# A change to a kernel

A Trainium2 kernel in raw Bass for eight cores. Each change is traced through the code before it is run; then its result is given, and at the end why.

## The inputs

From the reference program:

~~~python
kernel_name = 'mk_hybrid_d1_jaxref_r8_ad1b65'
~~~

The reference program's inputs, by name, type and shape, before any split over the cores:

~~~text
L0_attn_a_x: float32 [4, 1024, 128]
L0_attn_a_w_qkv: float32 [384, 128]
L0_attn_a_b_qkv: float32 [384]
L0_attn_a_w_o: float32 [128, 128]
L0_attn_a_b_o: float32 [128]
L0_attn_b_Wq: float32 [128, 128]
L0_attn_b_bq: float32 [128]
L0_attn_b_Wk: float32 [128, 128]
L0_attn_b_bk: float32 [128]
L0_attn_b_Wv: float32 [128, 128]
L0_attn_b_bv: float32 [128]
L0_attn_b_Wo: float32 [128, 128]
L0_attn_b_bo: float32 [128]
L0_ffn_Wg: float32 [8, 128]
L0_ffn_W1: float32 [8, 352, 128]
L0_ffn_W2: float32 [8, 352, 128]
L0_ffn_W3: float32 [8, 128, 352]
~~~

## The kernel

This version passes the check below. Parts that the changes do not touch are left out, as marked.

~~~python
from contextlib import ExitStack
import concourse.bass as bass
from concourse import mybir
F32 = mybir.dt.float32
F32R = mybir.dt.float32r
I32 = mybir.dt.int32
U32 = mybir.dt.uint32
ALU = mybir.AluOpType
ACT = mybir.ActivationFunctionType
AX_X = mybir.AxisListType.X
CORES = 8
P = 128
B, N, D = 4, 1024, 128
# ... lines 14 to 16 left out
E, HID, TOP = 8, 352, 2
# ... lines 18 to 21 left out
CT = 4
CHUNK = CT * P
HID_PARTS = -(-HID // P)
HID_PAD = HID_PARTS * P
ROUND = 1.5 * 2.0 ** 30
assert P == 128
def slots(tiles):
    return TOP * tiles + E - 1
MAX_SLOTS = slots(TILES)
EVEN_SLOTS = MAX_SLOTS + MAX_SLOTS % 2
HID_RING = 3
GH = 4
GROUPS = NB // GH
STRIP = P // GH
# ... lines 36 to 42 left out
    def sb(self, name, shape, dt=F32):
        return self.ctx.enter_context(self.nc.sbuf_tensor(name, shape, dt))
    def sem(self, name):
        return self.ctx.enter_context(self.nc.semaphore(name))
PACKS = {
    "pack_first": (("ident", (P,)), ("wkv_a", (2 * D,)), ("bkv_a", (2 * D,))),
    "pack_fold": (("wq_a", (D,)), ("wo_a", (D,)), ("bq_a", (P,)), ("bo_a", (D,)), ("head_mask", (P,))),
    "pack_r": (("wg", (E,)), ("iota", (E,)), ("before", (P,)), ("ones", (P,)), ("minus_iota", (P,)), ("slot_code", (EVEN_SLOTS,)),
# ... lines 51 to 54 left out
def size(shape):
    n = 1
    for count in shape:
        n *= count
    return n
class Pack:
# ... lines 61 to 63 left out
    def __getitem__(self, name):
        at = 0
        for other, shape in PACKS[self.name]:
            if other == name:
                part = self.all[:, at:at + size(shape)]
# ... lines 69 to 73 left out
            at += size(shape)
        raise KeyError(name)
class Steps:
    def __init__(self, eng, sem):
        self.eng, self.sem, self.n = eng, sem, 0
    def did(self, ins):
        ins.then_inc(self.sem, 1)
        self.n += 1
        return self.n
    def wait(self, n):
        self.eng.wait_ge(self.sem, n)
# ... lines 85 to 87 left out
    def sb(self, name, shape, dt=F32):
        return self.ctx.enter_context(self.nc.sbuf_tensor(f"{self.tag}_{name}", shape, dt))
    def psum(self, name, shape):
        return self.ctx.enter_context(self.nc.psum_tensor(f"{self.tag}_{name}", shape, F32))
    def sem(self, name):
        return self.c.sem(f"{self.tag}_{name}")
def keep_warm(nc, dst, src, count):
    for _ in range(count):
        nc.tensor.matmul(dst, src[:, 0:P], src, start=True, stop=True)
class Norm:
# ... lines 98 to 108 left out
    def sums(self, own, tiles):
        for t in tiles:
            own.did(self.nc.vector.bn_stats(self.stats[:, t, :], self.c.x[:, t, :]))
    def variances(self, own, tiles):
        nc = self.nc
        own.wait(own.n)
        for t in tiles:
            done = own.did(nc.vector.bn_aggr(self.moments[:, t, :], self.stats[:, t, :]))
        own.wait(done)
        at = slice(tiles[0], tiles[-1] + 1)
        nc.vector.tensor_scalar(self.std[:, at], self.moments[:, at, 1], EPS, None, ALU.add).then_inc(self.var_ready, 1)
    def root_by_pool(self, pool, tiles, count):
        at = slice(tiles[0], tiles[-1] + 1)
        pool.wait_ge(self.var_ready, count)
        self.nc.gpsimd.tensor_tensor(self.std[:, at], self.std[:, at], self.c.minus_half[:, at], ALU.pow).then_inc(self.std_ready, 1)
    def root(self, act, tiles, count):
        at = slice(tiles[0], tiles[-1] + 1)
        act.wait_ge(self.var_ready, count)
        self.nc.scalar.activation(self.std[:, at], self.std[:, at], ACT.Sqrt).then_inc(self.std_ready, 1)
    def invert(self, dve, own, tiles, count):
        at = slice(tiles[0], tiles[-1] + 1)
        dve.wait_ge(self.std_ready, count)
        if self.by_pool:
            return
        own.wait(own.did(self.nc.vector.reciprocal(self.std[:, at], self.std[:, at])))
    def invert_for_scalar(self, dve, own, tiles, count, ready):
        at = slice(tiles[0], tiles[-1] + 1)
        self.invert(dve, own, tiles, count)
        self.nc.vector.scalar_tensor_tensor(out=self.shift[:, at], in0=self.moments[:, at, 0], scalar=-1.0, in1=self.std[:, at],
                                            op0=ALU.mult, op1=ALU.mult).then_inc(ready, 1)
# ... lines 139 to 141 left out
    def apply(self, dst, t):
        return self.nc.vector.tensor_scalar(dst, self.c.x[:, t, :], self.moments[:, t, 0:1], self.std[:, t:t + 1],
                                            ALU.subtract, ALU.mult)
class Padded:
    BY_VECTOR, BY_SCALAR = (0, 1), (2, 3)
    def __init__(self, nc, c, ctx):
        self.nc, self.c = nc, c
        def sb(name, shape, dt=F32):
            return ctx.enter_context(nc.sbuf_tensor(name, shape, dt))
        self.k_pad = [[sb(f"k_pad{u}_{h}", [P, N], F32R) for h in range(GH)] for u in range(2)]
        self.v_all = sb("v_all", [P, TILES, NB, STRIP])
        self.hid = [sb(f"hid{u}", [P, HID_PAD]) for u in range(HID_RING)]
    def zero(self, done):
        for hid in self.hid:
            self.nc.gpsimd.memset(hid[:, HID:], 0.0).then_inc(done, 1)
        for pads in self.k_pad:
            for pad in pads:
                self.nc.gpsimd.memset(pad[:].bitcast(F32), 0.0).then_inc(done, 1)
        half = TILES // 2
        for a in (0, half):
            self.nc.gpsimd.memset(self.v_all[:, a:a + half], 0.0).then_inc(done, 1)
def attention_a(nc, c, io, padded, norm, next_norm):
    HALVES = ((0, CT), (CT, TILES))
    with ExitStack() as ctx:
# ... lines 166 to 170 left out
        xnt = s.sb("xnt", [P, N])
# ... lines 172 to 176 left out
        warm = s.sb("warm", [P, CHUNK])
        rooted = s.sb("rooted", [P, 1])
        p_t = [s.psum(f"p_t{u}", [P, CHUNK]) for u in range(2)]
        p_kv = [s.psum(f"p_kv{n}", [P, 512]) for n in range(2)]
        p_fold = s.psum("p_fold", [P, 4, D])
        p_y = [s.psum(f"p_y{u}", [P, CT, D]) for u in range(2)]
# ... lines 183 to 188 left out
        xt_ready = s.sem("xt_ready")
# ... lines 190 to 199 left out
        y_ready = s.sem("y_ready")
# ... lines 201 to 207 left out
        def _(sp):
# ... lines 209 to 212 left out
            sp.dma_start(c.pack_r.all[:], io["pack_r"]).then_inc(later_in, 16)
            for e in range(0, E, E // 4):
                at = slice(e, e + E // 4)
                sp.dma_start(c.w_in[:, at], io["w_in"][:, at]).then_inc(later_in, 16)
            for e in range(0, E, E // 2):
                at = slice(e, e + E // 2)
                sp.dma_start(c.w_out[:, at], io["w_out"][:, at]).then_inc(later_in, 16)
# ... lines 220 to 226 left out
        def _(act):
            act.wait_ge(warmed, 1)
            nc.scalar.activation(rooted[:], warm[:, 0:1], ACT.Sqrt)
            for u, (lo, hi) in enumerate(HALVES):
                norm.root(act, range(lo, hi), u + 1)
            for u, (lo, hi) in enumerate(HALVES):
                act.wait_ge(xt_ready, u + 1)
                nc.scalar.activation(xnt[:, lo * P:hi * P], p_t[u][:], ACT.Copy).then_inc(xnt_ready, 1)
            act.wait_ge(vkwo_ready, 1)
            nc.scalar.activation(vk_wo[:], p_fold[:, 1], ACT.Copy).then_inc(vkwo_copied, 1)
            act.wait_ge(fold_ready, 1)
            nc.scalar.activation(fold[:], p_fold[:, 2], ACT.Copy).then_inc(fold_copied, 1)
# ... lines 239 to 244 left out
        def _(dve):
            own = Steps(dve, own_step)
            nc.vector.memset(warm[:], 1.0).then_inc(warmed, 1)
            for u, (lo, hi) in enumerate(HALVES):
                dve.wait_ge(x_in[u], 16)
                norm.statistics(own, range(lo, hi))
            for u, (lo, hi) in enumerate(HALVES):
                norm.invert(dve, own, range(lo, hi), u + 1)
                for t in range(lo, hi):
                    last = norm.apply(xn[:, t, :], t)
                last.then_inc(xn_ready, 1)
            dve.wait_ge(first_here, 16)
            for n in range(TILES):
                dve.wait_ge(kv_ready, n + 1)
                if n >= 4:
                    dve.wait_ge(vk_ready, n - 3)
                nc.vector.tensor_tensor(kv[n % 4][:], p_kv[n % 2][:, 0:2 * D], bkv, ALU.add).then_inc(kv_copied, 1)
            dve.wait_ge(fold_here, 16)
            dve.wait_ge(vk_ready, TILES)
            nc.vector.tensor_tensor(vk[:], p_fold[:, 0], mask, ALU.mult).then_inc(vk_masked, 1)
            dve.wait_ge(fold_copied, 1)
            nc.vector.tensor_tensor(bias[:], p_fold[:, 3], bo, ALU.add).then_inc(biased, 1)
            dve.wait_ge(biased, 1)
            for u, (lo, hi) in enumerate(HALVES):
                own.did(nc.vector.tensor_tensor(c.x[:, lo:hi, :], c.x[:, lo:hi, :],
                                                bias[:].unsqueeze(1).broadcast_to([P, CT, D]), ALU.add))
            for u, (lo, hi) in enumerate(HALVES):
                dve.wait_ge(y_ready, u + 1)
                own.wait(own.n)
                nc.vector.tensor_tensor(c.x[:, lo:hi, :], c.x[:, lo:hi, :], p_y[u][:], ALU.add).then_inc(x_done, 1)
                if u:
                    next_norm.invert_for_scalar(dve, own, range(0, CT), 1, next_inverted)
                dve.wait_ge(x_done, u + 1)
                next_norm.statistics(own, range(lo, hi))
        @block.tensor
        def _(pe):
            def vk_of(n):
                pe.wait_ge(kv_copied, n + 1)
                nc.tensor.matmul(p_fold[:, 0], kv[n % 4][:, D:2 * D], kv[n % 4][:, 0:D],
                                 start=n == 0, stop=n == TILES - 1).then_inc(vk_ready, 1)
            pe.wait_ge(warmed, 1)
            keep_warm(nc, p_y[0][:].rearrange("p t d -> p (t d)"), warm[:], WARM_FIRST)
            pe.wait_ge(first_here, 16)
            for u, (lo, hi) in enumerate(HALVES):
                pe.wait_ge(xn_ready, u + 1)
                for t in range(lo, hi):
                    last = nc.tensor.transpose(p_t[u][:, (t - lo) * P:(t - lo + 1) * P], xn[:, t, :], c.ident)
                last.then_inc(xt_ready, 1)
            for n in range(TILES):
                pe.wait_ge(xnt_ready, n // CT + 1)
                if n >= 2:
                    pe.wait_ge(kv_copied, n - 1)
                nc.tensor.matmul(p_kv[n % 2][:, 0:2 * D], xnt[:, n * P:(n + 1) * P], wkv,
                                 start=True, stop=True).then_inc(kv_ready, 1)
                if n >= 1:
                    vk_of(n - 1)
            vk_of(TILES - 1)
            pe.wait_ge(fold_here, 16)
            pe.wait_ge(vk_masked, 1)
            nc.tensor.matmul(p_fold[:, 1], vk[:], wo, start=True, stop=True).then_inc(vkwo_ready, 1)
            pe.wait_ge(vkwo_copied, 1)
            nc.tensor.matmul(p_fold[:, 2], wq, vk_wo[:], start=True, stop=True)
            nc.tensor.matmul(p_fold[:, 3], bq, vk_wo[:], start=True, stop=True).then_inc(fold_ready, 1)
            pe.wait_ge(fold_copied, 1)
            for u, (lo, hi) in enumerate(HALVES):
                for t in range(lo, hi):
                    last = nc.tensor.matmul(p_y[u][:, t - lo, :], xnt[:, t * P:(t + 1) * P], fold[:], start=True, stop=True)
                last.then_inc(y_ready, 1)
            keep_warm(nc, p_t[0][:], xnt[:, 0:CHUNK], WARM_LAST)
def feed_forward(nc, c, padded, tag, T, norm, next_norm=None, out=None):
    S = slots(T)
    ROWS = TOP * T * P
    HALF = T // 2
    HALVES = ((0, HALF), (HALF, T))
# ... lines 319 to 325 stand in the diff
        first = T == TILES
        rows = c.pack_r["rows1" if first else "rows2"]
        spare = c.pack_r["spare"][:, 0:S + S % 2]
        x_rows, y_rows = c.x_rows[0:T * P, :], c.y_rows
        x_table = x_rows.rearrange("(p t) d -> p t d", t=T)
        y_table = y_rows[0:ROWS, :].rearrange("(k p t) d -> p k t d", k=TOP, t=T)
        xnt = s.sb("xnt", [P, T * P])
        best = s.sb("best", [P, T, 8])
# ... lines 334 to 340 stand in the diff
        bases = s.sb("bases", [P, E + 1])
        place_of = s.sb("place_of", [P, T, E])
        placed = s.sb("placed", [P, T, TOP, E])
        place = s.sb("place", [P, T, TOP])
        code = s.sb("code", [P, T, TOP])
        minus_low = s.sb("minus_low", [P, T, TOP])
        unused = s.sb("unused", [P, CODES])
        in_slot = s.sb("in_slot", [P, ITEMS, CODES])
        slot_value = s.sb("slot_value", [P, ITEMS, CODES], F32R)
        at_row = s.sb("at_row", [P, ITEMS, P], F32R)
        y_index = s.sb("y_index", [P, CODES], I32)
        x_index = s.sb("x_index", [P, CODES], I32)
        ended = s.sb("ended", [1, S, E - 1])
# ... lines 354 to 368 stand in the diff
        xnt_copied = sem("xnt_copied")
        scores_ready = sem("scores_ready")
        consts_ready = sem("consts_ready")
        chosen_ready = sem("chosen_ready")
        rank_ready = sem("rank_ready")
        item_ready = sem("item_ready")
        table_ready = sem("table_ready")
        index_ready = sem("index_ready")
# ... lines 377 to 390 stand in the diff
        y_here = [sem(f"y_here{u}") for u in range(2)]
# ... lines 392 to 397 stand in the diff
            for u, (lo, hi) in enumerate(HALVES):
                if u:
                    sp.wait_ge(xn_ready, HALF)
                sp.dma_start(x_table[:, lo:hi], c.xn[:, lo:hi, :]).then_inc(x_stored, 16)
            sp.wait_ge(scattered, 16 * S)
            for u, (lo, hi) in enumerate(HALVES):
                sp.dma_start(y_in[u][:], y_table[:, :, lo:hi, :]).then_inc(y_here[u], 16)
            if out is not None:
                for u, (lo, hi) in enumerate(HALVES):
                    sp.wait_ge(x_added, (u + 1) * HALF)
                    sp.dma_start(out[:, lo:hi, :], c.x[:, lo:hi, :]).then_inc(stored, 16)
                sp.wait_ge(stored, 32)
        @block.gpsimd
        def _(pool):
            def gather(j):
                nc.gpsimd.indirect_dma_start(x_slot[:, j, :], None, x_rows,
                                             bass.IndirectOffsetOnAxis(ap=x_index[:, j:j + 1].bitcast(U32), axis=0)).then_inc(gathered[j % len(gathered)], 16)
            def scatter(j):
                pool.wait_ge(y_copied, j + 1)
                nc.gpsimd.indirect_dma_start(y_rows, bass.IndirectOffsetOnAxis(ap=y_index[:, j:j + 1].bitcast(U32), axis=0),
                                             y_slot[:, j, :], None).then_inc(scattered, 16)
            pool.wait_ge(x_stored, 32)
            pool.wait_ge(index_ready, 1)
            for j in range(AHEAD):
                gather(j)
            for j in range(S):
                if j + AHEAD < S:
                    gather(j + AHEAD)
                scatter(j)
        @block.scalar
        def _(act):
            nc.scalar.activation(before[:], c.pack_r["before"], ACT.Copy).then_inc(consts_ready, 1)
            nc.scalar.activation(ones[:], c.pack_r["ones"], ACT.Copy).then_inc(consts_ready, 1)
            for u, (lo, hi) in enumerate(HALVES):
# ... lines 432 to 454 stand in the diff
                    next_norm.root(act, range(lo, hi), u + 1)
                    if u == 0:
                        for t in range(lo, hi):
                            if t == lo:
                                act.wait_ge(next_shifted, 1)
                            next_norm.apply_by_scalar(c.xn[:, t, :], t)
        @block.vector
        def _(dve):
            own = Steps(dve, own_step)
            def then(ins):
# ... lines 465 to 470 stand in the diff
            for u, (lo, hi) in enumerate(HALVES):
                score = p_score[u][:, 0:HALF * E].rearrange("p (t e) -> p t e", t=HALF)
                dve.wait_ge(scores_ready, u + 1)
                for t in range(lo, hi):
                    last = own.did(nc.vector.max(best[:, t, :], score[:, t - lo, :]))
                own.wait(last)
                for t in range(lo, hi):
                    own.did(nc.vector.max_index(best_at[:, t, :], best[:, t, :], score[:, t - lo, :]))
            own.wait(own.n)
# ... lines 480 to 488 stand in the diff
            then(nc.vector.tensor_tensor(placed[:], onehot[:], place_of[:].unsqueeze(2).broadcast_to([P, T, TOP, E]), ALU.mult))
            then(nc.vector.tensor_reduce(place[:], placed[:], axis=AX_X, op=ALU.add))
            then(nc.vector.tensor_scalar(code[:], place[:], -(P - 1) / 2.0, ROUND, ALU.add, ALU.add))
            then(nc.vector.scalar_tensor_tensor(out=minus_low[:], in0=code[:], scalar=-ROUND, in1=place[:], op0=ALU.add, op1=ALU.subtract))
            items = code[:].rearrange("p t k -> p (t k)")
            then(nc.vector.tensor_tensor(in_slot[:], c.pack_r["slot_code"][:, 0:CODES].unsqueeze(1).broadcast_to([P, ITEMS, CODES]),
                                         items.unsqueeze(2).broadcast_to([P, ITEMS, CODES]), ALU.is_equal))
            own.did(nc.vector.tensor_tensor(
# ... lines 497 to 504 stand in the diff
            nc.vector.tensor_scalar(x_index[:], y_index[:], T * P - 1, None, ALU.bitwise_and).then_inc(index_ready, 1)
            then(nc.vector.tensor_tensor(ended[:], bases[0:1, 1:E].unsqueeze(1).broadcast_to([1, S, E - 1]),
# ... lines 507 to 523 stand in the diff
                    if k:
                        own.wait(own.n)
                    for t in range(lo, hi):
                        done = nc.vector.scalar_tensor_tensor(out=c.x[:, t, :], in0=y_in[u][:, k, t - lo, :], scalar=best[:, t, k:k + 1],
                                                              in1=c.x[:, t, :], op0=ALU.mult, op1=ALU.add)
                        if k:
                            done.then_inc(x_added, 1)
                        else:
                            own.did(done)
                if next_norm is not None:
                    if u:
                        next_norm.invert_for_scalar(dve, own, range(0, HALF), 1, next_shifted)
                    dve.wait_ge(x_added, (u + 1) * HALF)
                    next_norm.statistics(own, range(lo, hi))
# ... lines 538 to 544 stand in the diff
                        pe.wait_ge(xn_ready, t - lo + 1)
                    last = nc.tensor.transpose(p_xnt[u][:, (t - lo) * P:(t - lo + 1) * P], c.xn[:, t, :], c.ident)
                last.then_inc(xnt_ready, 1)
            for u, (lo, hi) in enumerate(HALVES):
                pe.wait_ge(xnt_copied, u + 1)
                for t in range(lo, hi):
                    last = nc.tensor.matmul(p_score[u][:, (t - lo) * E:(t - lo + 1) * E], xnt[:, t * P:(t + 1) * P], c.pack_r["wg"],
                                            start=True, stop=True)
                last.then_inc(scores_ready, 1)
# ... lines 554 to 604 stand in the diff
    UT = 2
    UQ = UT * P
    UNITS = GROUPS * OWN_TILES // UT
    HALF = N // 2
    PAIR = HALF // UQ
    PAIRS = TILES // PAIR
    SLOTS = GH * PAIRS
    LEAD = 7
    TWICE_AT = (1, 3, 5, 7, 9, 11)
    RING = 3
    O_COPY_AT, O_T_AT, O_AT = 2, 4, 5
    PASS_1 = {(0, i): [LEAD + i] for i in range(SLOTS - LEAD + 1)}
    behind = SLOTS + 1
    for step in range(1, UNITS):
        for i in range(SLOTS):
            through = min(behind + 1 + int(i in TWICE_AT), step * SLOTS + i + 1 + LEAD, UNITS * SLOTS)
            PASS_1[step, i] = list(range(behind, through))
            behind = through
    MAX_AT = [next(i for i in range(SLOTS) if (step + 1) * SLOTS - 1 in PASS_1[step, i]) for step in range(UNITS)]
    MAX_T_AT = [at + (1 if step == 0 else 3) for step, at in enumerate(MAX_AT)]
    ADD_MAX_AT = [at + (1 if step == 0 else 4) for step, at in enumerate(MAX_AT)]
    OUT_T_AT, OUT_COPY_AT, OUT_AT, OUT_ADD_AT = 8, 9, 11, 12
    assert UT * GH * 2 == SLOTS and RING * 2 < 8
    with ExitStack() as ctx:
        s = Stage(nc, c, ctx, tag)
        sem = s.sem
        whole = [s.sb(f"whole{u}", [P, HALF]) for u in range(2)]
        xn = c.xn
        xnt = [s.sb(f"xnt{u}", [P, HALF]) for u in range(2)]
        q_st = [s.sb(f"q_st{g}", [P, OWN], F32R) for g in range(GROUPS)]
        k_st = [s.sb(f"k_st{u}", [P, N], F32R) for u in range(2)]
        k_pad, v_all = padded.k_pad, padded.v_all
        low = [s.sb(f"low{n}", [P, HALF], F32R) for n in range(2)]
        bias = s.sb("bias", [P, D])
        row_max = [s.sb(f"row_max{u}", [P, UT, GH, 2]) for u in range(2)]
        unit_max = s.sb("unit_max", [P, UT, GH])
        neg_max = [s.sb(f"neg_max{u}", [P, UT, GH, STRIP]) for u in range(2)]
        prob = [s.sb(f"prob{n}", [P, PAIR, UQ]) for n in range(2 * GH)]
        o_t = [s.sb(f"o_t{u}", [P, UQ]) for u in range(2)]
        inv_den = s.sb("inv_den", [P, UT, GH])
        o_nat = s.sb("o_nat", [P, OWN_TILES, D])
        o_nat_t = [s.sb(f"o_nat_t{u}", [P, UQ]) for u in range(2)]
        bank = [s.psum(f"bank{n}", [P, HALF]) for n in range(8)]
        p_s, p_e, p_o, p_m = bank[0:RING], bank[RING:2 * RING], bank[6], bank[7]
        exp_warm = s.sb("exp_warm", [P, 1])
        WARM_LAST = 2
        LAST_UNIT = (UNITS - 1) * SLOTS
        E_LAST = [p_e[(LAST_UNIT + n) % RING] for n in range(RING)] + [p_s[1], p_s[2]]
        def e_bank(n):
            return p_e[n % RING] if n < LAST_UNIT else E_LAST[(n - LAST_UNIT) % len(E_LAST)]
        def e_before(n):
            i = n - LAST_UNIT
            if i < RING:
                return n - RING + 1
            return n - len(E_LAST) + 1 if i >= len(E_LAST) else 0
        own_step = sem("own_step")
        neg_zeroed = sem("neg_zeroed")
        ones_ready = sem("ones_ready")
        xn_ready = sem("xn_ready")
        xt_ready = sem("xt_ready")
        xnt_ready = sem("xnt_ready")
# ... lines 666 to 691 left out
        y_ready = sem("y_ready")
# ... lines 693 to 695 left out
        FREE = [bank[n] for n in (5, 6, 3, 4)]
# ... lines 697 to 700 left out
        def late(step, slot, after=0):
            return [n for n, (at, first) in LATE.items() if at * SLOTS + first == step * SLOTS + slot - after]
        def proj_bank(n):
            if n < FIRST:
                return (bank[5], bank[6], p_m)[n]
# ... lines 706 to 715 left out
        def strip(h):
            return slice(STRIP * h, STRIP * (h + 1))
        def alone(h, half):
            for heads, done in ((padded.BY_VECTOR, vector_alone), (padded.BY_SCALAR, scalar_alone)):
                if h in heads:
                    return done, half * len(heads) + heads.index(h) + 1
        def own_strip(h, half):
            at = slice(half * HALF, (half + 1) * HALF)
            return k_pad[0][h][strip(h), at], k_st[0][strip(h), at].bitcast(F32)
# ... lines 725 to 738 left out
        def _(pool):
# ... lines 740 to 742 left out
            for n in range(FIRST, len(PROJ)):
# ... lines 744 to 751 left out
                nc.gpsimd.tensor_tensor(stack_of(n), whole[n % 2][:], low[n % 2][:].bitcast(F32),
                                        ALU.subtract).then_inc(pool_stack_ready, 1)
                if n == len(PROJ) - 1:
                    own = c.x[:, 0:OWN_TILES, :]
                    pool.wait_ge(bias_copied, 1)
                    nc.gpsimd.tensor_tensor(own, own, bias[:].unsqueeze(1).broadcast_to([P, OWN_TILES, D]),
                                            ALU.add).then_inc(biased, 1)
# ... lines 759 to 761 left out
        def _(act):
            def copy_xt(u):
                act.wait_ge(xt_ready, u + 1)
                nc.scalar.activation(xnt[u][:], bank[3 + u][:], ACT.Copy).then_inc(xnt_ready, 1)
            def alone_of(half):
                act.wait_ge(stack_ready, 2 + half)
                for h in padded.BY_SCALAR:
                    dst, src = own_strip(h, half)
                    nc.scalar.activation(dst, src, ACT.Copy).then_inc(scalar_alone, 1)
            def low_of(n):
# ... lines 772 to 778 left out
                nc.scalar.activation(low[n % 2][:], proj_bank(n)[:], ACT.Identity, bias=low_bias, scale=low_rows).then_inc(low_ready, 1)
# ... lines 780 to 783 left out
            def copy_v(u):
                act.wait_ge(v_ready, u + 1)
                act.wait_ge(ones_ready, 1)
                nc.scalar.activation(v_all[:, u * CT:(u + 1) * CT, :, 0:DB],
                                     bank[3 + u][:].rearrange("p (t h d) -> p t h d", t=CT, h=NB), ACT.Copy).then_inc(v_copied, 1)
# ... lines 789 to 794 left out
            def copy_o(n):
# ... lines 796 to 798 left out
                nc.scalar.activation(o_t[n % 2][:], p_o[:, 0:UQ], ACT.Copy).then_inc(o_copied, 1)
            def copy_nat_t(n, src):
                act.wait_ge(nat_t_ready, n + 1)
                nc.scalar.activation(o_nat_t[n][:], src[:, 0:UQ], ACT.Copy).then_inc(nat_t_copied, 1)
            for u in range(2):
                copy_xt(u)
# ... lines 805 to 811 left out
            nc.scalar.activation(exp_warm[:], c.ident[:, 0:1], ACT.Exp)
# ... lines 813 to 829 left out
        def _(dve):
            own = Steps(dve, own_step)
            def stack(n):
# ... lines 833 to 835 left out
                nc.vector.scalar_tensor_tensor(out=stack_of(n), in0=proj_bank(n)[:], scalar=by_row, in1=low[n % 2][:].bitcast(F32),
                                               op0=ALU.add, op1=ALU.subtract).then_inc(stack_ready, 1)
# ... lines 838 to 845 left out
            def negate_max(u):
                rows = neg_max[u % 2]
                dve.wait_ge(max_done, (u + 1) * SLOTS)
                own.did(nc.vector.tensor_tensor(unit_max[:], row_max[u % 2][:, :, :, 0], row_max[u % 2][:, :, :, 1], ALU.max))
                own.wait(own.n)
                own.did(nc.vector.tensor_scalar(rows[:, :, :, MAX_ROW].bitcast(F32R), unit_max[:], -1.0, None, ALU.mult))
                own.wait(own.n)
                nc.vector.scalar_tensor_tensor(out=rows[:, :, :, MAX_ROW + 1].bitcast(F32R), in0=unit_max[:], scalar=-1.0,
                                               in1=rows[:, :, :, MAX_ROW], op0=ALU.mult, op1=ALU.subtract).then_inc(m_ready, 1)
            def add_max(u):
                g, at = unit(u)
                dve.wait_ge(mt_ready, u + 1)
                queries = q_st[g][:, at:at + UQ]
                nc.vector.tensor_tensor(queries, p_m[:, 0:UQ], queries.bitcast(F32), ALU.add).then_inc(qm_ready, 1)
            def scale_output(u):
                g, at = unit(u)
                dve.wait_ge(ot_ready, u + 1)
                heads = p_m[:, 0:UQ].rearrange("p (t h r) -> p t h r", t=UT, h=GH)
                own.did(nc.vector.reciprocal(inv_den[:], heads[:, :, :, DB]))
                own.wait(own.n)
                dst = o_nat[:, at // P:at // P + UT, g * GH * DB:(g + 1) * GH * DB].rearrange("p t (h d) -> p t h d", h=GH)
                nc.vector.tensor_tensor(dst, heads[:, :, :, 0:DB], inv_den[:].unsqueeze(3).broadcast_to([P, UT, GH, DB]),
                                        ALU.mult).then_inc(o_done, 1)
            def add_y(n, src):
                dve.wait_ge(y_ready, n + 1)
                tiles = range(n * UT, (n + 1) * UT)
                at = slice(tiles[0], tiles[-1] + 1)
                nc.vector.tensor_tensor(c.x[:, at, :], c.x[:, at, :], src[:, 0:UQ].rearrange("p (t d) -> p t d", t=UT),
                                        ALU.add).then_inc(x_added, 1)
# ... lines 875 to 877 left out
            for t in range(CT, TILES):
                last = norm.apply(xn[:, t, :], t)
            last.then_inc(xn_ready, 1)
# ... lines 881 to 890 left out
            nc.vector.tensor_tensor(bias[:], p_m[:, 0:D], c.pack_b["bo_b"], ALU.add).then_inc(bias_copied, 1)
# ... lines 892 to 910 left out
        def _(pe):
            def transposes(u):
                if u:
                    pe.wait_ge(xn_ready, 1)
                for t in range(CT):
                    last = nc.tensor.transpose(bank[3 + u][:, t * P:(t + 1) * P], xn[:, u * CT + t, :], c.ident)
                last.then_inc(xt_ready, 1)
            def project(n):
# ... lines 919 to 935 left out
                nc.tensor.matmul(proj_bank(n)[:], w[:, g, :], xnt[half][:], start=True, stop=True).then_inc(proj_ready, 1)
            def values(u):
                pe.wait_ge(xnt_ready, u + 1)
                for t in range(CT):
                    last = nc.tensor.matmul(bank[3 + u][:, t * P:(t + 1) * P], xnt[u][:, t * P:(t + 1) * P], c.pack_b["wv_b"],
                                            start=True, stop=True)
                last.then_inc(v_ready, 1)
# ... lines 943 to 945 left out
            def scores(n):
                u, t, h, half = tile_of(n)
                g, at = unit(u)
# ... lines 949 to 955 left out
                nc.tensor.matmul(p_s[n % RING][:], q_st[g][:, at + t * P:at + (t + 1) * P],
                                 k_pad[g % 2][h][:, half * HALF:(half + 1) * HALF], start=True, stop=True).then_inc(s_ready, 1)
            def transpose_max(u):
                pe.wait_ge(m_ready, u + 1)
                pe.wait_ge(bias_copied, 1)
                passed = [n for n, at in LATE.items() if at < (u, MAX_T_AT[u])]
                if passed:
                    pe.wait_ge(whole_ready, max(passed) - FIRST + 1)
                for t in range(UT):
                    last = nc.tensor.transpose(p_m[:, t * P:(t + 1) * P], neg_max[u % 2][:, t].rearrange("p h r -> p (h r)"), c.ident)
                last.then_inc(mt_ready, 1)
            def scores_t(n):
                u, i = n // SLOTS, n % SLOTS
                g, at = unit(u)
# ... lines 970 to 976 left out
                for a in range(PAIR):
                    first = (pair * PAIR + a) * P
                    last = nc.tensor.matmul(e_bank(n)[:, a * UQ:(a + 1) * UQ], k_pad[g % 2][h][:, first:first + P],
                                            q_st[g][:, at:at + UQ], start=True, stop=True)
                last.then_inc(st_ready, 1)
            def output(u, pair):
# ... lines 983 to 986 left out
                for a in range(PAIR):
                    blk = pair * PAIR + a
                    for h in range(GH):
                        last = nc.tensor.matmul(p_o[STRIP * h:STRIP * (h + 1), 0:UQ], v_all[:, blk, g * GH + h, :],
                                                prob[pair % 2 * GH + h][:, a, :], start=blk == 0, stop=blk == TILES - 1)
                last.then_inc(pv_done, 1)
            def transpose_output(u):
# ... lines 994 to 997 left out
                pe.wait_ge(whole_ready, max(n for n, at in LATE.items() if at < (u + 2, O_T_AT)) - FIRST + 1)
                for t in range(UT):
                    last = nc.tensor.transpose(p_m[:, t * P:(t + 1) * P], o_t[u % 2][:, t * P:(t + 1) * P], c.ident)
                last.then_inc(ot_ready, 1)
            def transpose_nat(n, dst):
                pe.wait_ge(o_done, UNITS - 1 + n)
                for t in range(UT):
                    last = nc.tensor.transpose(dst[:, t * P:(t + 1) * P], o_nat[:, n * UT + t, :], c.ident)
                last.then_inc(nat_t_ready, 1)
            def project_out(n, dst):
                pe.wait_ge(nat_t_copied, n + 1)
                for t in range(UT):
                    last = nc.tensor.matmul(dst[:, t * D:(t + 1) * D], o_nat_t[n][:, t * P:(t + 1) * P], c.pack_b["wo_b"],
                                            start=True, stop=True)
                last.then_inc(y_ready, 1)
# ... lines 1013 to 1046 left out
            keep_warm(nc, p_e[0][:], q_st[0][:], WARM_LAST)
            transpose_output(UNITS - 1)
            keep_warm(nc, p_e[0][:], q_st[0][:], WARM_LAST)
            transpose_nat(1, p_s[2])
            keep_warm(nc, p_e[0][:], q_st[0][:], WARM_LAST)
            project_out(1, p_s[0])
            keep_warm(nc, p_e[0][:], q_st[0][:], 2 * WARM_LAST)
def program(nc, io, out):
    with ExitStack() as ctx:
# ... lines 1056 to 1059 left out
        c.pack_first, c.pack_fold, c.pack_r, c.pack_b = (Pack(ctx, nc, name) for name in PACKS)
        c.ident, c.iota = c.pack_first["ident"], c.pack_r["iota"]
        c.w_in, c.w_out = c.sb("w_in", [P, E, 2, HID]), c.sb("w_out", [P, E, HID_PARTS, D])
# ... lines 1063 to 1071 left out
def layouts(a):
# ... lines 1073 to 1075 left out
    wo_a = g["L0_attn_a_w_o"].T.reshape(NA, D // NA, D).transpose(1, 0, 2).reshape(D, D)
    w_in = np.stack([g["L0_ffn_W1"].transpose(2, 0, 1), g["L0_ffn_W2"].transpose(2, 0, 1)], 2)
    w_out = np.zeros((E, HID_PAD, D), np.float32)
    w_out[:, :HID] = g["L0_ffn_W3"].transpose(0, 2, 1)
    w_out = w_out.reshape(E, HID_PARTS, P, D).transpose(2, 0, 1, 3)
# ... lines 1081 to 1087 left out
    for keys, (name, low) in enumerate((("q", Q_LOW), ("k", K_LOW))):
# ... lines 1089 to 1093 left out
        rows = slice(low * DB, (low + 1) * DB)
# ... lines 1095 to 1097 left out
    shared = {
        "wkv_a": w_qkv[D:].T, "wq_a": w_qkv[:D], "wo_a": wo_a,
        "bkv_a": np.broadcast_to(b_qkv[D:], (P, 2 * D)), "bq_a": np.broadcast_to(b_qkv[:D, None], (D, P)),
        "bo_a": np.broadcast_to(g["L0_attn_a_b_o"], (P, D)),
        "head_mask": (np.arange(P)[:, None] % NA == np.arange(P)[None, :] % NA).astype(np.float32),
        "ident": np.eye(P, dtype=np.float32),
# ... lines 1104 to 1107 left out
        "bv_b": np.broadcast_to(g["L0_attn_b_bv"][:, None], (D, P)),
        "wo_b": g["L0_attn_b_Wo"],
        "bo_b": np.broadcast_to(g["L0_attn_b_bo"], (P, D)),
        "wg": g["L0_ffn_Wg"].T,
        "w_in": w_in, "w_out": w_out,
        "iota": np.broadcast_to(np.arange(E, dtype=np.float32), (P, E)),
        "before": (token[:, None] < token[None, :]).astype(np.float32),
        "ones": np.ones((P, P), np.float32),
        "minus_iota": np.broadcast_to(-token, (P, P)),
        "slot_code": np.broadcast_to((ROUND + P * np.arange(EVEN_SLOTS)).astype(np.float32), (P, EVEN_SLOTS)),
        "slot_at": np.broadcast_to((P * np.arange(MAX_SLOTS)).astype(np.float32), (P, MAX_SLOTS)),
# ... lines 1119 to 1125 left out
    for core in range(CORES):
# ... lines 1127 to 1144 left out
~~~

## The check

Each version is built for the chip and then run in the instruction-level simulator with its race detector on. The run must end, and the outputs must be finite and agree with the reference within bounds. A version can fail by a data race, a semaphore race, a deadlock, NaN or inf, wrong values, a read of memory that it has not written, or a refusal by the build. The simulator fills memory that was never written with NaN and refuses most reads of bytes that still belong to an earlier tile.

## Change 1, to the kernel above

~~~diff
--- before.py
+++ after.py
@@ -319,7 +319,11 @@
     ITEMS = T * TOP
     CODES = S + S % 2
     AHEAD = 6
-    WARM_RANK, WARM_TABLE, WARM_GATHER = 2, 2, 3
+    WARM_RANK, WARM_TABLE, WARM_GATHER = 1, 1, 3
+    PITCH = T + 2
+    GROUP = 4
+    XT_LEAD, HID_LAG, DOWN_LAG = 2, 2, 4
+    STEPS = range(-XT_LEAD, S + DOWN_LAG)
     with ExitStack() as ctx:
         s = Stage(nc, c, ctx, tag)
         sem = s.sem
@@ -334,7 +338,9 @@
         best_at = s.sb("best_at", [P, T, 8], U32)
         best_atf = s.sb("best_atf", [P, T, TOP])
         onehot = s.sb("onehot", [P, T, TOP, E])
-        chosen = s.sb("chosen", [P, T, E], F32R)
+        chosen = s.sb("chosen", [P, E, PITCH], F32R)
+        running = s.sb("running", [P, E, PITCH], F32R)
+        keep = s.sb("keep", [P, E, PITCH])
         before, ones = s.sb("before", [P, P], F32R), s.sb("ones", [P, P], F32R)
         padded_count = s.sb("padded_count", [P, E + 1])
         minus_round = s.sb("minus_round", [P, E + 1])
@@ -354,15 +360,14 @@
         experts_over = s.sb("experts_over", [1, S])
         expert = s.sb("expert", [1, S], I32)
         x_slot = s.sb("x_slot", [P, S, D])
-        xt = [s.sb(f"xt{u}", [P, P]) for u in range(2)]
         hid = padded.hid
-        hid_t = [s.sb(f"hid_t{u}", [P, HID_PAD]) for u in range(2)]
+        turned = [s.sb(f"turned{u}", [P, HID_PAD + P]) for u in range(3)]
         y_slot = s.sb("y_slot", [P, S, D])
         y_in = [s.sb(f"y_in{u}", [P, TOP, HALF, D]) for u in range(2)]
         silu_warm = s.sb("silu_warm", [P, 1])
         bank = [s.psum(f"bank{n}", [P, 512]) for n in range(8)]
         p_xnt, p_score, p_rank, p_table = bank[0:2], bank[2:4], bank[4], bank[5]
-        p_gate, p_up, p_hid, p_x, p_y = bank[0:2], bank[2:4], bank[4:6], bank[6], bank[7]
+        p_gate, p_up, p_turn, p_y = bank[0:2], bank[2:4], bank[4:6], bank[6:8]
         own_step = sem("own_step")
         xn_ready = sem("xn_ready")
         xnt_ready = sem("xnt_ready")
@@ -377,14 +382,11 @@
         expert_ready = sem("expert_ready")
         x_stored = sem("x_stored")
         gathered = [sem(f"gathered{u}") for u in range(AHEAD + 2)]
-        xt_ready = sem("xt_ready")
-        xt_copied = sem("xt_copied")
-        gate_ready = sem("gate_ready")
-        up_ready = sem("up_ready")
+        both_ready = sem("both_ready")
         silu_done = sem("silu_done")
         mult_done = sem("mult_done")
-        hid_t_ready = sem("hid_t_ready")
-        hid_t_copied = sem("hid_t_copied")
+        turn_ready = sem("turn_ready")
+        turn_copied = sem("turn_copied")
         y_ready = sem("y_ready")
         y_copied = sem("y_copied")
         scattered = sem("scattered")
@@ -392,6 +394,11 @@
         x_added = sem("x_added")
         next_shifted = sem("next_shifted")
         stored = sem("stored")
+        def turns(j):
+            hidden, x = 0 <= j - HID_LAG < S, 0 <= j + XT_LEAD < S
+            return hidden, x
+        def turned_at(j):
+            return j + XT_LEAD + 1
         block = ctx.enter_context(nc.Block())
         @block.sync
         def _(sp):
@@ -432,23 +439,14 @@
                 act.wait_ge(xnt_ready, u + 1)
                 nc.scalar.activation(xnt[:, lo * P:hi * P], p_xnt[u][:, 0:HALF * P], ACT.Copy).then_inc(xnt_copied, 1)
             nc.scalar.activation(silu_warm[:], c.ident[:, 0:1], ACT.Silu)
-            def copy_xt(j):
-                act.wait_ge(xt_ready, j + 1)
-                if j >= 2:
-                    act.wait_ge(up_ready, j - 1)
-                nc.scalar.activation(xt[j % 2][:], p_x[:, 0:P], ACT.Copy).then_inc(xt_copied, 1)
-            copy_xt(0)
-            for j in range(S + 2):
-                if j < S:
-                    act.wait_ge(gate_ready, j + 1)
-                    if j >= HID_RING:
-                        act.wait_ge(hid_t_ready, j - HID_RING + 1)
+            for j in STEPS:
+                if 0 <= j < S:
+                    act.wait_ge(both_ready, j + 1)
                     nc.scalar.activation(hid[j % HID_RING][:, 0:HID], p_gate[j % 2][:, 0:HID], ACT.Silu).then_inc(silu_done, 1)
-                if j + 1 < S:
-                    copy_xt(j + 1)
-                if j >= 2:
-                    act.wait_ge(y_ready, j - 1)
-                    nc.scalar.activation(y_slot[:, j - 2, :], p_y[:, 0:D], ACT.Copy).then_inc(y_copied, 1)
+                done = j - DOWN_LAG
+                if done >= 0:
+                    act.wait_ge(y_ready, done + 1)
+                    nc.scalar.activation(y_slot[:, done, :], p_y[done % 2][:, 0:D], ACT.Copy).then_inc(y_copied, 1)
             if next_norm is not None:
                 nc.scalar.activation(silu_warm[:], c.ident[:, 0:1], ACT.Sqrt)
                 for u, (lo, hi) in enumerate(HALVES):
@@ -465,6 +463,10 @@
                 own.wait(own.did(ins))
             own.did(nc.vector.memset(minus_round[:], -ROUND))
             own.did(nc.vector.memset(padded_count[:, 0:1], ROUND))
+            own.did(nc.vector.memset(chosen[:].bitcast(F32), 0.0))
+            ones_set = own.did(nc.vector.memset(keep[:], 1.0))
+            own.wait(ones_set)
+            own.did(nc.vector.memset(keep[:, :, 0:1], 0.0))
             norm.invert(dve, own, range(HALF, T), 2)
             for t in range(HALF, T):
                 norm.apply(c.xn[:, t, :], t).then_inc(xn_ready, 1)
@@ -480,9 +482,11 @@
             then(nc.vector.tensor_copy(best_atf[:], best_at[:, :, 0:TOP]))
             then(nc.vector.tensor_tensor(onehot[:], c.iota.unsqueeze(1).unsqueeze(1).broadcast_to([P, T, TOP, E]),
                                          best_atf[:].unsqueeze(3).broadcast_to([P, T, TOP, E]), ALU.is_equal))
-            nc.vector.tensor_tensor(chosen[:], onehot[:, :, 0, :], onehot[:, :, 1, :], ALU.add).then_inc(chosen_ready, 1)
+            then(nc.vector.tensor_tensor(chosen[:, :, 1:T + 1].rearrange("p e t -> p t e"), onehot[:, :, 0, :], onehot[:, :, 1, :], ALU.add))
+            nc.vector.tensor_tensor_scan(running[:].rearrange("p e t -> p (e t)"), keep[:].rearrange("p e t -> p (e t)"),
+                                         chosen[:].bitcast(F32).rearrange("p e t -> p (e t)"), 0.0, ALU.mult, ALU.add).then_inc(chosen_ready, 1)
             dve.wait_ge(rank_ready, 1)
-            rank = p_rank[:, 0:(T + 1) * E].rearrange("p (t e) -> p t e", e=E)
+            rank = p_rank[:, 0:E * PITCH].rearrange("p (e t) -> p t e", e=E)
             then(nc.vector.tensor_scalar(padded_count[:, 1:], rank[:, T, :], (P - 1) / 2.0, ROUND, ALU.add, ALU.add))
             then(nc.vector.tensor_tensor_scan(bases[:], padded_count[:], minus_round[:], 0.0, ALU.add, ALU.add))
             then(nc.vector.tensor_tensor(place_of[:], rank[:, 0:T, :], bases[:, 0:E].unsqueeze(1).broadcast_to([P, T, E]), ALU.add))
@@ -497,8 +501,9 @@
                 slot_value[:], in_slot[:], rows.rearrange("p t k -> p (t k)").unsqueeze(2).broadcast_to([P, ITEMS, CODES]), ALU.mult))
             own.wait(own.n)
             low = minus_low[:].rearrange("p t k -> p (t k)")
-            for n in range(ITEMS):
-                nc.vector.tensor_scalar(at_row[:, n, :], c.pack_r["minus_iota"], low[:, n:n + 1], None, ALU.is_equal).then_inc(item_ready, 1)
+            for n in range(0, ITEMS, GROUP):
+                nc.vector.tensor_tensor(at_row[:, n:n + GROUP, :], c.pack_r["minus_iota"].unsqueeze(1).broadcast_to([P, GROUP, P]),
+                                        low[:, n:n + GROUP].unsqueeze(2).broadcast_to([P, GROUP, P]), ALU.is_equal).then_inc(item_ready, 1)
             dve.wait_ge(table_ready, 1)
             then(nc.vector.scalar_tensor_tensor(out=unused[:], in0=p_table[:, 0:CODES], scalar=0.0, in1=spare, op0=ALU.is_equal, op1=ALU.mult))
             then(nc.vector.scalar_tensor_tensor(out=y_index[:], in0=p_table[:, 0:CODES], scalar=-1.0, in1=unused[:], op0=ALU.add, op1=ALU.add))
@@ -507,17 +512,16 @@
                                          c.pack_r["slot_at"][0:1, 0:S].unsqueeze(2).broadcast_to([1, S, E - 1]), ALU.is_le))
             then(nc.vector.tensor_reduce(experts_over[:], ended[:], axis=AX_X, op=ALU.add))
             nc.vector.tensor_copy(expert[:], experts_over[:]).then_inc(expert_ready, 1)
-            for j in range(S + 1):
-                if j < S:
+            for j in STEPS:
+                if 0 <= j < S:
                     dve.wait_ge(silu_done, j + 1)
-                    dve.wait_ge(up_ready, j + 1)
                     h = hid[j % HID_RING][:, 0:HID]
                     nc.vector.tensor_tensor(h, h, p_up[j % 2][:, 0:HID], ALU.mult).then_inc(mult_done, 1)
-                if j >= 1:
-                    dve.wait_ge(hid_t_ready, j)
-                    if j >= 3:
-                        dve.wait_ge(y_ready, j - 2)
-                    nc.vector.tensor_copy(hid_t[(j - 1) % 2][:], p_hid[(j - 1) % 2][:, 0:HID_PAD]).then_inc(hid_t_copied, 1)
+                hidden, x = turns(j)
+                if hidden or x:
+                    dve.wait_ge(turn_ready, turned_at(j))
+                    at = slice(0 if hidden else HID_PAD, HID_PAD + P if x else HID_PAD)
+                    nc.vector.tensor_copy(turned[j % 3][:, at], p_turn[j % 2][:, at]).then_inc(turn_copied, 1)
             for u, (lo, hi) in enumerate(HALVES):
                 dve.wait_ge(y_here[u], 16)
                 for k in range(TOP):
@@ -538,7 +542,7 @@
         @block.tensor
         def _(pe):
             def warm(count):
-                keep_warm(nc, p_y[:], xnt[:, 0:CHUNK], count)
+                keep_warm(nc, p_y[1][:], xnt[:, 0:CHUNK], count)
             for u, (lo, hi) in enumerate(HALVES):
                 for t in range(lo, hi):
                     if u:
@@ -554,51 +558,48 @@
             warm(WARM_RANK)
             pe.wait_ge(consts_ready, 2)
             pe.wait_ge(chosen_ready, 1)
-            for back in range(1, T + 1):
-                nc.tensor.matmul(p_rank[:, back * E:(T + 1) * E], ones[:], chosen[:, 0:T + 1 - back, :].rearrange("p t e -> p (t e)"),
-                                 start=back == 1, stop=False, skip_group_check=True)
-            nc.tensor.matmul(p_rank[:, 0:T * E], before[:], chosen[:].rearrange("p t e -> p (t e)"),
+            nc.tensor.matmul(p_rank[:, 0:E * PITCH], ones[:], running[:].rearrange("p e t -> p (e t)"),
+                             start=True, stop=False, skip_group_check=True)
+            nc.tensor.matmul(p_rank[:, 0:E * PITCH].rearrange("p (e t) -> p e t", e=E)[:, :, 0:T], before[:], chosen[:, :, 1:T + 1],
                              start=False, stop=True, skip_group_check=True).then_inc(rank_ready, 1)
             warm(WARM_TABLE)
             for n in range(ITEMS):
-                pe.wait_ge(item_ready, n + 1)
+                if n % GROUP == 0:
+                    pe.wait_ge(item_ready, n // GROUP + 1)
                 last = nc.tensor.matmul(p_table[:, 0:CODES], at_row[:, n, :], slot_value[:, n, :], start=n == 0, stop=n == ITEMS - 1)
             last.then_inc(table_ready, 1)
             warm(WARM_GATHER)
-            def transpose_x(j):
-                pe.wait_ge(gathered[j % len(gathered)], 16 * (j // len(gathered) + 1))
-                if j:
-                    pe.wait_ge(xt_copied, j)
-                nc.tensor.transpose(p_x[:, 0:P], x_slot[:, j, :], c.ident).then_inc(xt_ready, 1)
-            transpose_x(0)
             pe.wait_ge(expert_ready, 1)
             experts = {}
-            for j in range(S + 2):
-                if j < S:
-                    e = pe.value_load(expert[0:1, j:j + 1], min_val=0, max_val=E - 1)
-                    experts[j] = e
-                    pe.wait_ge(xt_copied, j + 1)
-                    for n, (bank_of, ready, freed) in enumerate(((p_gate, gate_ready, silu_done), (p_up, up_ready, mult_done))):
-                        if j >= 2:
-                            pe.wait_ge(freed, j - 1)
-                        nc.tensor.matmul(bank_of[j % 2][:, 0:HID], xt[j % 2][:],
-                                         c.w_in[:, bass.ds(e, 1), n, :].rearrange("p a h -> p (a h)"), start=True, stop=True).then_inc(ready, 1)
-                if 1 <= j <= S:
-                    pe.wait_ge(mult_done, j)
-                    if j >= 3:
-                        pe.wait_ge(hid_t_copied, j - 2)
+            for j in STEPS:
+                if 0 <= j < S:
+                    experts[j] = pe.value_load(expert[0:1, j:j + 1], min_val=0, max_val=E - 1)
+                    pe.wait_ge(turn_copied, turned_at(j - XT_LEAD))
+                    for n, bank_of in enumerate((p_gate, p_up)):
+                        if j >= 2 and n == 0:
+                            pe.wait_ge(mult_done, j - 1)
+                        last = nc.tensor.matmul(bank_of[j % 2][:, 0:HID], turned[(j - XT_LEAD) % 3][:, HID_PAD:],
+                                                c.w_in[:, bass.ds(experts[j], 1), n, :].rearrange("p a h -> p (a h)"), start=True, stop=True)
+                    last.then_inc(both_ready, 1)
+                hidden, x = turns(j)
+                if hidden:
+                    pe.wait_ge(mult_done, j - HID_LAG + 1)
                     for n in range(HID_PARTS):
-                        last = nc.tensor.transpose(p_hid[(j - 1) % 2][:, n * P:(n + 1) * P], hid[(j - 1) % HID_RING][:, n * P:(n + 1) * P], c.ident)
-                    last.then_inc(hid_t_ready, 1)
-                if j + 1 < S:
-                    transpose_x(j + 1)
-                if j >= 2:
-                    pe.wait_ge(hid_t_copied, j - 1)
-                    if j >= 3:
-                        pe.wait_ge(y_copied, j - 2)
+                        last = nc.tensor.transpose(p_turn[j % 2][:, n * P:(n + 1) * P], hid[(j - HID_LAG) % HID_RING][:, n * P:(n + 1) * P], c.ident)
+                if x:
+                    nxt = j + XT_LEAD
+                    pe.wait_ge(gathered[nxt % len(gathered)], 16 * (nxt // len(gathered) + 1))
+                    last = nc.tensor.transpose(p_turn[j % 2][:, HID_PAD:HID_PAD + P], x_slot[:, nxt, :], c.ident)
+                if hidden or x:
+                    last.then_inc(turn_ready, 1)
+                done = j - DOWN_LAG
+                if done >= 0:
+                    pe.wait_ge(turn_copied, turned_at(done + HID_LAG))
+                    if done >= 2:
+                        pe.wait_ge(y_copied, done - 1)
                     for n in range(HID_PARTS):
-                        last = nc.tensor.matmul(p_y[:, 0:D], hid_t[j % 2][:, n * P:(n + 1) * P],
-                                                c.w_out[:, bass.ds(experts[j - 2], 1), n, :].rearrange("p a d -> p (a d)"),
+                        last = nc.tensor.matmul(p_y[done % 2][:, 0:D], turned[(done + HID_LAG) % 3][:, n * P:(n + 1) * P],
+                                                c.w_out[:, bass.ds(experts[done], 1), n, :].rearrange("p a d -> p (a d)"),
                                                 start=n == 0, stop=n == HID_PARTS - 1)
                     last.then_inc(y_ready, 1)
 def softmax_attention(nc, c, tag, norm, next_norm, padded):
~~~

### Trace

1. Hunks in order.
 - Constants: warm counts 1, 1, 3; `PITCH = T + 2`, `GROUP = 4`, leads and lags 2, 2, 4, `STEPS`.
 - SBUF: `chosen`, `running`, `keep` are [P, E, PITCH]. `turned` is three [P, 512] tiles replacing `xt` and `hid_t`.
 - PSUM: `p_turn` is banks 4 and 5, `p_y` is banks 6 and 7.
 - Semaphores: `both_ready`, `turn_ready`, `turn_copied` replace six older ones. Helpers are `turns` and `turned_at`.
 - ACT loop: Silu at step j, copy of y for j-4. The `hid_t_ready` wait is removed.
 - DVE: three memsets, a scan, a strided `rank`, and `at_row` in groups of four. The loop does the multiply and one merged copy.
 - PE: `warm` into bank 7, two rank matmuls, grouped `item_ready` waits, and a loop over `STEPS`.

2. Rank arithmetic. `chosen[e, 0]` and `chosen[e, T+1]` stay 0, and tile t sits at column t+1. `keep` is 0 in column 0, so the mult/add scan restarts for each expert: running[e,0]=0, running[e,1]=tile 0, running[e,T]=all tiles. The `ones` matmul sums over partitions. The `before` matmul adds `chosen[:, :, 1:T + 1]` to columns 0..T-1. Column T holds the total that `rank[:, T, :]` reads. This equals the old sum. With T=8 the output is 80 columns, within one bank. The first matmul has `start=True` and covers all 80, so the second one accumulates.

3. Order on the DVE for those. `own.wait(ones_set)` precedes the zeroing of `keep[:, :, 0:1]`. The later `own.wait(own.n)` before `best_atf` covers that memset. The write of `chosen` goes through `then`, so the scan reads landed bytes. The scan carries `chosen_ready`, which PE awaits. Every byte of `chosen` and `keep` is written before it is read. Both scan inputs start at partition 0.

4. Operand legality. The F32R moving slice starts at column 1 with inner count T (even) and row pitch T+2. Four-byte element alignment holds. The Trainium skill does not name a stricter rule for this dtype, so a small build risk stays. `chosen[:].bitcast(F32)` in a memset matches how the F32R `k_pad` tiles are zeroed.

5. `at_row` groups. ITEMS is 16 or 8, so `item_ready` reaches 4 or 2. PE at n=0 waits 1, at n=4 waits 2, at n=12 waits 4. In0 and in1 both broadcast to [P, 4, P]. The count matches.

6. Turn counts, with S=23 (T=8). `STEPS` is -2..26. `x` holds for j=-2..20 and `hidden` for j=2..24, so every step from -2 to 24 increments `turn_ready` and `turn_copied` once. `turned_at(-2)`=1, `turned_at(24)`=27. The counts agree.

7. First trips. At j=-2, PE transposes x 0 into bank 4 and DVE copies 384:512 into `turned[1]`. At j=0, PE waits `turn_copied` ≥ 1 and reads `turned[(0-2)%3]` = `turned[1]`. This matches. Banks 4 and 5 were last read as `p_rank` and `p_table` before `expert_ready`, on which PE waits before the loop.

8. Does removing the `hid_t_ready` wait expose `hid`? Silu j overwrites `hid[j%3]`, last transposed (item j-3) at PE step j-1. ACT waits `both_ready` ≥ j+1, set by the up matmul of step j, issued after those transposes. The TensorE page of the Trainium skill says matmuls start and end in program order. Closed.

9. Gate and up banks. At j=10 PE waits `mult_done` ≥ 9, item 8's multiply. DVE had waited for Silu 8, so both banks are free. DVE's dropped `up_ready` wait is covered through `both_ready` → Silu → `silu_done`.

10. `turned` reuse. The copy at DVE step j overwrites what PE read at step j-1, both for gate/up of item j-1 and for y of item j-5. DVE waits for the turn of step j, later on the same PE queue. Closed.

11. Gathers. PE step 5 needs x 7, which Pool issues after `y_copied` ≥ 1. y 0 is made at PE step 4. At step d+4, x d+6 needs y d-1, made at step d+3. No cycle. A second gather on `gathered[0]` (item 8) follows `y_copied` ≥ 2, after PE's wait for item 0.

12. `p_turn` reuse: what keeps PE from overwriting `p_turn[j % 2]` before DVE has copied step j-2? No wait stands in the turning part itself. For 0 ≤ j < S it comes from the gate part: `pe.wait_ge(turn_copied, turned_at(j - XT_LEAD))`, exactly the copy of step j-2. At j=10 that is ≥ 11, DVE step 8's copy. Closed there.

13. The same question at j=S=23. `if 0 <= j < S` is false, so that wait is gone. `hidden` is true (item 21). The only wait before the transposes is `pe.wait_ge(mult_done, j - HID_LAG + 1)`, ≥ 22, item 21's multiply. On DVE, step 21 runs the multiply of item 21 and then the `tensor_copy` from `p_turn[21 % 2]`, bank 5. The multiply is before the copy, so its increment says nothing about the copy. PE step 23 writes `p_turn[23 % 2]`, also bank 5, columns 0:384.

14. Could an earlier PE wait order it? Step 22's gate wait is `turned_at(20)` = 23, the copy of step 20. Step 22's down wait is done=18, `turned_at(20)`, the same. Step 22's `mult_done` waits are ≤ 21. The `y_copied` wait there is 17, tied to ACT for y 16. The down wait of step 23 is `turned_at(21)` = 24, but it is issued after the transposes. Nothing orders the copy of step 21 before them.

15. Step 24 repeats it: hidden item 22 waits `mult_done` ≥ 23. Bank 4 is being read by DVE's step 22 copy, which follows that multiply. The step 23 down wait reaches only the step 21 copy. With T=4, S=15, steps 15 and 16 have the same gap. PE may be released by the multiply just as DVE starts reading the bank; the PSUM page of the Trainium skill calls a TensorE write against a VectorE read in one bank and quadrant a collision.

16. The y path closes: `p_y[done % 2]` waits `y_copied` ≥ done-1, the copy of done-2. Warm writes to bank 7 precede its first real use on the same queue.

17. Weighing: arithmetic, counts and progress hold. The unordered pair in the drain steps S and S+1 of each feed-forward is independent of any hidden line. The builder's view of the odd-column F32R slice is a lesser risk. The forecast is a data race on `p_turn` between the PE transposes and the DVE copy of two steps earlier.

Verdict before the run: it fails with a data race (chance of passing: 8 in 100).

### Result

The version failed with a data race.

~~~text
PsumBankConflict: PSUM bank conflict (core 0): PE WRITE(f1_bank5) and the earlier DVE READ(f1_bank5) both use PSUM bank 5, partitions 0-31, and nothing orders them: the earlier instruction is DVE instruction #158 and engine PE is only synchronized with DVE instructions through #157.
Prior Instruction I-755 : DVE TensorCopy wait:S[f1_turn_ready]>=24 out=[dt.float32@f1_turned0_set:[[512, 128], [1, 384]]] in=[dt.float32@f1_bank5_set:[[512, 128], [1, 384]]]  update:S[f1_turn_copied]++1
Current Instruction I-2005 :  PE Matmult wait:S[f1_mult_done]>=22 out=[dt.float32@f1_bank5_set:[[512, 128], [1, 128]]] in=[dt.float32@pack_first_set:[[640, 128], [1, 128]], dt.float32@hid0_set:[[384, 128], [1, 128]]] start_tensor_calc=True stop_tensor_calc=True is_transpose=True tile_size=(128, 128) tile_position=(0, 0) 
~~~

## Trying a fix

Steps 13 and 14 found this fault. In the message, PE's transpose into f1_bank5 waits only for f1_mult_done >= 22, item 21's multiply, DVE #157; the bank's reader is DVE #158, the TensorCopy behind f1_turn_ready >= 24, step 21's copy. Step 15's twin in bank 4 needs the same wait.

~~~diff
--- before.py
+++ after.py
@@ -585,4 +585,6 @@
                 if hidden:
                     pe.wait_ge(mult_done, j - HID_LAG + 1)
+                    if j >= S:
+                        pe.wait_ge(turn_copied, turned_at(j - 2))
                     for n in range(HID_PARTS):
                         last = nc.tensor.transpose(p_turn[j % 2][:, n * P:(n + 1) * P], hid[(j - HID_LAG) % HID_RING][:, n * P:(n + 1) * P], c.ident)
~~~

At steps S and S+1 PE now waits for turn_copied >= 24 and 25 when S is 23, the copies of steps 21 and 22. Both counts are reached from turns PE issued earlier, so no cycle appears. Earlier steps keep the gate part's wait. A hidden second fault could remain in the drain or in the second feed-forward, but steps 8 to 11 and 16 find the other reuses ordered. Chance of passing: 88 in 100.

The patched version passed the check.

The run confirms that the patched version passes the whole check; it was not run on a chip. The patch cures the fault at steps S and S+1 by waiting for the copies that read the same banks. It gives up no part of the change and only the unsafe overlap of the drain transposes with those copies. The need for the wait at step 24 rests on the code, since no run tested it alone.

## Why change 1 failed

The deciding rule is the one that the message applies and step 15 cites: two engines on one bank and quadrant must be ordered. Before the change, `pe.wait_ge(hid_t_copied, j - 2)` guarded every hidden transpose from j = 3, the drain trip included.

On a chip an overlap raises a collision and the read can return wrong data, and the transpose can also overwrite bytes not yet copied, so a run on the chip can give wrong results.

The trace in hindsight. Steps 12 to 15 decided it, and they hold: step 12 found the gate part's wait, step 13 its absence at j = 23, step 14 excluded earlier waits. The second unordered pair, at step 24 on bank 4, has no message of its own; the patched version covers it, and likewise the drain for S = 15. Step 4's doubt about the odd-column F32R slice is settled for the build and simulator only, since the patched version leaves that slice unchanged. The values T = 8 and T = 4, on which the counts of S and ITEMS rest, come from left-out lines; the message bears out only the S = 23 case.

To carry over. When a software-pipelined loop reuses a buffer under a wait that belongs to another stage, check the trips, such as those of the drain, where that stage's `if` is false. A semaphore raised by an earlier instruction on the reading engine does not cover its later copy.
